# A change to a kernel

A Trainium2 kernel in raw Bass. Each change is traced through the code before it is run; then its result is given, and at the end why.

## The inputs

From the reference program:

~~~python
kernel_name = 'mk_prb_d2_jaxref_r8_92b0a2'
~~~

The reference program's inputs, by name, type and shape:

~~~text
L0_attn_x: float32 [1, 2048, 128]
L0_attn_norm_weight: float32 [128]
L0_attn_Wk: float32 [64, 128]
L0_attn_Wv: float32 [128, 128]
L0_attn_Wq: float32 [64, 128]
L0_attn_eta: float32 [64]
L0_attn_Wout: float32 [128, 128]
L0_ffn_w_gate: float32 [128, 16]
L0_ffn_w_noise: float32 [128, 16]
L0_ffn_W1: float32 [16, 128, 256]
L0_ffn_b1: float32 [16, 256]
L0_ffn_W2: float32 [16, 256, 128]
L0_ffn_b2: float32 [16, 128]
L1_attn_wq: float32 [1, 128, 128]
L1_attn_wk: float32 [1, 128, 128]
L1_attn_wv: float32 [1, 128, 128]
L1_attn_wo: float32 [128, 128]
L1_ffn_w1_w: float32 [512, 128]
L1_ffn_w1_s: float32 [512]
L1_ffn_w2_w: float32 [512, 128]
L1_ffn_w2_s: float32 [512]
L1_ffn_h1_w: float32 [512, 512]
L1_ffn_h1_s: float32 [512]
L1_ffn_h2_w: float32 [512, 512]
L1_ffn_h2_s: float32 [512]
L1_ffn_w3_w: float32 [128, 512]
L1_ffn_w3_s: float32 [128]
~~~

## The kernel

This version passes the check below. Parts that the changes do not touch are left out, as marked.

~~~python
from contextlib import ExitStack
import numpy as np
import concourse.bass as bass
from concourse import mybir
ALU = mybir.AluOpType
ACT = mybir.ActivationFunctionType
AX = mybir.AxisListType
F32 = mybir.dt.float32
I32 = mybir.dt.int32
F16, BF16 = mybir.dt.float16, mybir.dt.bfloat16
P = 128
T, D = 2048, 128
NT = T // P
F = 64
HALF = 16
S = T // HALF
L = 2 * HALF
W = S
LAST = S - 2
SH = S // 2
N = float(F * D)
BANK = 512
EPS_LN, EPS_RMS, ETA_MIN = 1e-5, 1e-6, 1e-6
# ... lines 24 to 31 left out
LIMIT = 2.0 ** 15
C_ID, C_CAUSAL, C_ONES, C_END = 0, 128, 256, 384
PAD = 30
RW = PAD + L + 4
R_G, R_T, R_Q, R_CD, R_D, R_C, R_R, R_B, R_S, R_P, R_E = 0, 1, 2, 5, 6, 9, 10, 13, 14, 15, 16
SCAN = R_E + 1
# ... lines 38 to 44 stand in the diff
SET = 13
ACT_HIGH = 12
WT_TILE = 9
def shape_constants():
    c = np.zeros((P, C_END), np.float32)
    i = np.arange(P)
    c[:, C_ID:C_ID + P] = np.eye(P)
    c[:, C_CAUSAL:C_CAUSAL + P] = np.where(i[None, :] > i[:, None], -1e30, 0.0)
    c[:, C_ONES:C_ONES + P] = 1.0
    return c
class Order:
    def __init__(self, engine, semaphore):
        self.engine, self.semaphore, self.n, self.offset = engine, semaphore, 0, 0
    def did(self, instruction):
        instruction.then_inc(self.semaphore, 1)
        self.n += 1
        return self.n
    def need(self, n):
        self.engine.wait_ge(self.semaphore, n + self.offset)
def program(nc, a, out):
    with ExitStack() as ctx:
# ... lines 66 to 72 left out
        con = sb("con", [P, C_END])
        ident = con[:, C_ID:C_ID + P]
        ones = con[:, C_ONES:C_ONES + P]
# ... lines 76 to 85 left out
        st = sb("st", [P, NT, 6])
        mv = sb("mv", [P, NT, 2])
        lnt = sb("lnt", [P, 7, NT])
# ... lines 89 to 127 left out
        lane = take(10 * L).rearrange("p (r t) -> p r t", t=L)
        VB, MM, KD, FD, M2, MR, MZ, WJ, T0, T1 = range(10)
# ... lines 130 to 133 left out
        AL = take(2 * L).rearrange("p (j k) -> p j k", k=2)
        sc = take(7)
        rh, bound, agree = sc[:, 0:2], sc[:, 2:3], sc[:, 3:4]
        gcol, negm, rhb = sc[0:L, 4:5], sc[0:L, 5:6], sc[:, 6:7]
        wts, c0, c1 = take(L), take(HALF), take(L)
        U_LAST, UW, WM = (take(F)[0:L] for _ in range(3))
# ... lines 140 to 165 left out
        ident_b, causal_b = (second(P // 2).bitcast(BF16) for _ in range(2))
        qT1, kT1 = second(T), second(T)
        V1 = second(T).rearrange("p (n e) -> p n e", n=NT)
# ... lines 169 to 196 left out
        PS = ctx.enter_context(nc.psum_tensor("PS", [P, 8, BANK], F32))
# ... lines 198 to 211 left out
        xnt_done, xnt_act, eh_done, eh_act = (sem(n) for n in ("xnt_done", "xnt_act", "eh_done", "eh_act"))
        q_done, qphi_act, q_ready = sem("q_done"), sem("qphi_act"), sem("q_ready")
        last_done, last_act, mrow_ready = (sem(n) for n in ("last_done", "last_act", "mrow_ready"))
# ... lines 215 to 217 left out
        gcol_done, rh_ready, rhb_done, rhb_act, uw_ready, mw_done, mw_act = (
            sem(n) for n in ("gcol_done", "rh_ready", "rhb_done", "rhb_act", "uw_ready", "mw_done", "mw_act"))
        c0_ready, shift_done, agree_ready, count_done, flag_set = (sem(n) for n in ("c0_ready", "shift_done", "agree_ready", "count_done", "flag_set"))
        ao_done, x1_ready = sem("ao_done"), sem("x1_ready")
        token_ready, state_ready, pred_done, d2_ready, ss_done, s_ready = (
            sem(n) for n in ("token_ready", "state_ready", "pred_done", "d2_ready", "ss_done", "s_ready"))
        rows_ready, sum_done, sq_rows_ready, sq_done, var_s_ready, sd_s_ready = (
            sem(n) for n in ("rows_ready", "sum_done", "sq_rows_ready", "sq_done", "var_s_ready", "sd_s_ready"))
        gmt_done, gmt_act, gmw_done, gmw_act = (sem(n) for n in ("gmt_done", "gmt_act", "gmw_done", "gmw_act"))
        tab_in, small_in, h_in = sem("tab_in"), sem("small_in"), [sem(f"h_in{i}") for i in range(2)]
        var2_ready, sd2_ready, shift_ready, xn2_act, xn2_dve, xt2_done, xt2_act = (
            sem(n) for n in ("var2_ready", "sd2_ready", "shift_ready", "xn2_act", "xn2_dve", "xt2_done", "xt2_act"))
        wvo_done, wvo_act, turn_done, skip_done, skip_act, rope_dve, turned_dve, turned_pool = (
            sem(n) for n in ("wvo_done", "wvo_act", "turn_done", "skip_done", "skip_act", "rope_dve", "turned_dve", "turned_pool"))
        v1_done, v1_act = sem("v1_done"), sem("v1_act")
# ... lines 233 to 237 left out
        scales_ready, mask_act = sem("scales_ready"), sem("mask_act")
# ... lines 239 to 244 left out
        def bank(b, rows=P, cols=BANK):
            return PS[0:rows, b, 0:cols]
# ... lines 247 to 274 left out
        def values_in(engine, ch):
            engine.wait_ge(vt_act, min(ch, 1) + 1)
            if ch >= 2:
                engine.wait_ge(vt_dve, ch - 1)
# ... lines 279 to 310 left out
        def general_path(engine, run):
            engine.wait_ge(flag_set, 1)
            agreed = engine.value_load(flag[0:1, 0:1], min_val=0, max_val=1)
            with engine.If(agreed == 0):
                run()
# ... lines 316 to 321 left out
        def _(pe):
            mm, tr = nc.tensor.matmul, nc.tensor.transpose
            def keep_warm(n, b):
                for _ in range(n):
                    mm(PS[:, b, :], warm[:, 0:P], warm[:, :], start=True, stop=True)
            pe.wait_ge(warm_set, 1)
            keep_warm(9, 7)
            pe.wait_ge(x_in[1], 16)
            keep_warm(4, 7)
            pe.wait_ge(var_ready, 1)
            keep_warm(3, 7)
            pe.wait_ge(early_in, 16 * 4)
            def turned_in(h):
                for n in range(8 * h, 8 * h + 8):
                    pe.wait_ge(xr_ready, n + 1)
                    i = tr(PS[:, n // 4, (n % 4) * P:(n % 4 + 1) * P], XR[:, n, :], ident)
                    if n % 4 == 3:
                        i.then_inc(xrt_done, 1)
            def values(ch):
                (pe.wait_ge(xrt_act, ch + 1) if ch < 3 else pe.wait_ge(xrt_dve, 1))
                mm(bank(ch), wvT[:, :], xrT[:, ch * BANK:(ch + 1) * BANK], start=True, stop=True).then_inc(v_done, 1)
            def keys(g):
                for h in range(2):
                    ch = 2 * g + h
                    i = mm(PS[F * h:F * h + F, 4 + g, :], wkT[:, :], xrT[:, ch * BANK:(ch + 1) * BANK], start=True, stop=True)
# ... lines 347 to 392 left out
            for b, (r0, cnt) in enumerate(LANE_RUNS):
                for r in range(r0, r0 + cnt):
                    i = tr(PS[0:W, b, (r - r0) * 3 * L:(r - r0 + 1) * 3 * L], G[0:3 * L, (r - 1) % (HALF + 1), 0:W], ident[0:3 * L, 0:3 * L])
                i.then_inc(lanes_done, 1)
            pe.wait_ge(late_in, 32)
            for b in range(2):
                for hf in range(2):
                    ch = 2 * b + hf
                    i = mm(PS[64 * hf:64 * hf + F, 4 + b, :], wqT[:, :], xrT[:, ch * BANK:(ch + 1) * BANK], start=True, stop=True)
            i.then_inc(q_done, 1)
            pe.wait_ge(xn_ready, NT)
            for n in range(NT):
                if n % 4 == 0:
                    pe.wait_ge(lanes_act, n // 4 + 1)
                i = tr(PS[:, n // 4, (n % 4) * P:(n % 4 + 1) * P], xn[:, n, :], ident)
                if n % 4 == 3:
                    i.then_inc(xnt_done, 1)
            tr(PS[0:L, 7, 0:F], KU[F:P, SH - 2, 1, :], con[F:P, C_ID + F:C_ID + P])
# ... lines 411 to 423 stand in the diff
                b = BEHIND_BANK[k]
                if k == 0:
                    pe.wait_ge(tables_ready, 1)
                if k == 2:
                    pe.wait_ge(sb_ready, 1)
# ... lines 429 to 435 left out
                elif k == 2:
# ... lines 437 to 447 left out
            for j in range(FAR):
                pe.wait_ge(fp_ready, j + 1)
                mm(PS[:, FAR_BANK, j * HALF:(L - 1) * HALF], ident, FPf[j % N_FP][:, 0:(L - 1 - j) * HALF], start=(j == 0), stop=(j == FAR - 1)).then_inc(far_done, 1)
# ... lines 451 to 456 left out
            def expert_output(c):
                whole = PS[:, c, :]
                mm(whole, ident, x[:, 4 * c:4 * c + 4, :].rearrange("p n d -> p (n d)"), start=True, stop=False)
                mm(whole, ident, xn[:, 4 * c:4 * c + 4, :].rearrange("p n d -> p (n d)"), start=False, stop=False)
                mm(whole, con[0:1, C_ONES:C_ONES + P], b2e[0:1, :].unsqueeze(1).broadcast_to([1, 4, D]), start=False, stop=False)
# ... lines 462 to 464 left out
            def memory_output(two, first, end):
                for k in range(first, end):
                    for c in (2 * two, 2 * two + 1):
                        h0 = F * (c % 2)
                        i = mm(PS[:, c, k * P:(k + 1) * P], QT[h0:h0 + F, (4 * two + k) * P:(4 * two + k + 1) * P], MW[h0:h0 + F, :], start=False, stop=(k == 3))
                        if k == 3:
                            i.then_inc(ao_done, 1)
            for j in range(FAR + 1, L):
# ... lines 473 to 495 stand in the diff
                    pe.wait_ge(token_ready, t + 1)
                    mm(PS[:, 4, 0:1], MS, kt, start=True, stop=True)
                    mm(PS[:, 5, 0:D], ones, DIAG, start=True, stop=True).then_inc(pred_done, 1)
                    pe.wait_ge(d2_ready, t + 1)
                    mm(PS[:, 6, 0:1], ones, d2, start=True, stop=True).then_inc(ss_done, 1)
# ... lines 501 to 505 left out
                tr(PS[:, 4, 0:F], MS, con[0:F, C_ID:C_ID + F]).then_inc(gmt_done, 1)
                pe.wait_ge(gmt_act, 1)
                mm(PS[0:F, 7, 0:D], MT, woutT[:, :], start=True, stop=True).then_inc(gmw_done, 1)
                pe.wait_ge(gmw_act, 2)
                for c in range(4):
                    expert_output(c)
                for two in range(2):
# ... lines 513 to 522 stand in the diff
            def normed(c):
                b = 4 * ((c + 1) % 2)
                pe.wait_ge(xn2_act, 2 * c + 2)
                pe.wait_ge(xn2_dve, 2 * c + 2)
                if c >= 2:
                    pe.wait_ge(xt2_act, c - 1)
                for n in range(4 * c, 4 * c + 4):
                    i = tr(PS[:, b, (n % 4) * P:(n % 4 + 1) * P], xn[:, n, :], ident)
                i.then_inc(xt2_done, 1)
            def projected(c):
                b = 4 * ((c + 1) % 2)
                xc = xT[:, c * BANK:(c + 1) * BANK]
                pe.wait_ge(xt2_act, c + 1)
                if c >= 2:
                    pe.wait_ge(rope_dve, 2 * c - 2)
                mm(bank(b + 2), wturn, xc, start=True, stop=True).then_inc(turn_done, 1)
                mm(bank(b + 3), wswap, xc, start=True, stop=True).then_inc(turn_done, 1)
# ... lines 540 to 543 left out
                mm(bank(b + 1), wskip, xc, start=True, stop=True).then_inc(skip_done, 1)
            def values(c):
                b = (4, 0, 5, 1)[c]
                pe.wait_ge(*((xt2_act, c + 3) if c < 2 else (skip_act, 2 * c + 2)))
                for n in range(4 * c, 4 * c + 4):
                    i = mm(PS[:, b, (n % 4) * P:(n % 4 + 1) * P], xT[:, n * P:(n + 1) * P], WVO, start=True, stop=True)
                i.then_inc(v1_done, 1)
# ... lines 551 to 572 left out
            def scores(t):
                if t % 4 == 0:
# ... lines 575 to 577 left out
                    pe.wait_ge(v1_act, max(t // 4 + 1, 2))
                if t == 0:
                    pe.wait_ge(mask_act, 2)
                if t == FULL:
                    pe.wait_ge(hA_ready, PER * FULL)
                for gi, c, cnt in groups_of(t):
# ... lines 584 to 588 left out
                    if last:
                        i = mm(PS[:, k, (cnt - 1) * P:cnt * P], ident_b, causal_b, start=False, stop=True)
                    i.then_inc(s_done, 1)
            def turn_round(t, gi, c, cnt):
# ... lines 593 to 595 left out
                for b in range(c, c + cnt):
                    i = tr(PS[:, 4 + gi % 2, (b - c) * P:(b - c + 1) * P], Pr[t % 2][:, b * P:(b + 1) * P], ident)
                i.then_inc(pt_done, 1)
            def weighted(t, gi, c, cnt):
# ... lines 600 to 602 left out
                for b in range(c, c + cnt):
                    i = mm(PS[:, 7, (t % 4) * D:(t % 4 + 1) * D], PT[t % 2][:, b * P:(b + 1) * P], V1[:, b, :], start=(b == 0), stop=(b == t))
                if c + cnt > t:
                    i.then_inc(pv_done, 1)
            for t in range(NT + 1):
# ... lines 608 to 612 left out
                if t < NT:
                    if t == 0:
                        pe.wait_ge(skip_act, 8)
                        pe.wait_ge(rope_dve, 8)
                        pe.wait_ge(v1_act, 4)
# ... lines 618 to 630 left out
            for layer, (wH, wL, sH, sL, done, read) in enumerate(((h1H, h1L, hAH, hAL, g1_done, g1_act), (h2H, h2L, hBH, hBL, g2_done, g2_act))):
                for ch in range(4):
                    cols = slice(ch * BANK, (ch + 1) * BANK)
                    (pe.wait_ge(low_ready, 4 * ch + 4) if layer else pe.wait_ge(gate_low, NU // 4 * (ch + 1)))
                    for m in range(HT4):
                        u = 4 * ch + m
                        if u >= 8:
                            pe.wait_ge(read, u - 7)
                        elif layer:
                            pe.wait_ge(g1_act, 8 + u + 1)
                        for k in range(HT4):
                            mm(bank(u % 8), wH[:, k, m * P:(m + 1) * P], sH[:, k, cols], start=(k == 0), stop=False)
                            i = mm(bank(u % 8), wL[:, k, m * P:(m + 1) * P], sL[:, k, cols], start=False, stop=(k == HT4 - 1))
                        i.then_inc(done, 1)
            for n in range(NT):
# ... lines 646 to 649 left out
                if n == 12:
                    pe.wait_ge(fits_ready, 1)
                    mm(PS[0:1, 7, 0:1], fits, con[:, C_ONES:C_ONES + 1], start=True, stop=True).then_inc(fits_done, 1)
# ... lines 653 to 658 left out
            def network():
                pe.wait_ge(gw_in, 32)
                pe.wait_ge(out_ready, 4)
                with pe.Fori(0, 4) as c:
                    xc = xT[:, bass.ds(c * BANK, BANK)]
                    for m in range(HT4):
                        mm(bank(m), w1T[:, m * P:(m + 1) * P], xc, start=True, stop=True)
                        mm(bank(4 + m), w2T[:, m * P:(m + 1) * P], xc, start=True, stop=True).then_inc(gz_done, 1)
                    for b0, w, src in ((0, h1G, gA), (4, h2G, gB)):
                        (pe.wait_ge(ga_ready, c * HT4 + HT4) if b0 == 0 else pe.wait_ge(gb_ready, c * 2 * HT4 + HT4))
                        for m in range(HT4):
                            for k in range(HT4):
                                i = mm(bank(b0 + m), w[:, k, m * P:(m + 1) * P], src[:, k, :], start=(k == 0), stop=(k == HT4 - 1))
# ... lines 672 to 680 left out
        def _(act):
            f = nc.scalar.activation
            o = Order(act, act_order)
            act.dma_start(con[:], a["shape_constants"]).then_inc(early_in, 16)
            act.dma_start(wkT[:], a["WkT"]).then_inc(early_in, 16)
            act.dma_start(wvT[:], a["WvT"]).then_inc(early_in, 16)
            def deviations_in(h):
                act.wait_ge(var_ready, h + 1)
                f(lnt[:, 0:2, 8 * h:8 * h + 8], lnt[:, 0:2, 8 * h:8 * h + 8], ACT.Sqrt).then_inc(sd_ready, 1)
            def values_out(ch):
                act.wait_ge(v_done, ch + 1)
                f(VT[:, ch * BANK:(ch + 1) * BANK], bank(ch), ACT.Copy).then_inc(vt_act, 1)
            def values_gram(r):
                b, s0, cnt = V_RUNS[r]
                act.wait_ge(vgram_done, r + 1)
                f(G[2 * L:3 * L, :, s0:s0 + cnt].rearrange("p j s -> p s j"), PS[0:L, b, 0:cnt * (HALF + 1)].rearrange("p (s j) -> p s j", s=cnt),
                  ACT.Copy).then_inc(vgram_act, 1)
            deviations_in(0)
            act.wait_ge(early_in, 16 * 4)
            for b in range(2):
                act.wait_ge(xrt_done, b + 1)
                f(xrT[:, b * BANK:(b + 1) * BANK], bank(b), ACT.Copy, scale=normw[:, 0:1]).then_inc(xrt_act, 1)
# ... lines 703 to 706 left out
            def keys(g):
                act.wait_ge(k_done, g + 1)
                e = KE[:, g * BANK:(g + 1) * BANK]
                o.need(o.did(f(e, bank(4 + g), ACT.Relu, scale=-1.0)))
                f(e, e, ACT.Exp, scale=-1.0).then_inc(kphi_act, 1)
            def scaled_keys(g):
                c0, c1 = K2 * g, K2 * (g + 1)
# ... lines 714 to 716 left out
                f(KU[:, c0:c1, 1, 0:HALF], KU[:, c0:c1, 0, 0:HALF], ACT.Copy, scale=etac[:, 0:1]).then_inc(ku_act, 1)
                f(KU[:, c0:c1 - 1, 1, HALF:L], KU[:, c0 + 1:c1, 0, 0:HALF], ACT.Copy, scale=etac[:, 0:1]).then_inc(ku_act, 1)
            def next_keys(h, g):
                c = K2 * (g + h)
                h0, h1 = slice(F * h, F * h + F), slice(F * (1 - h), F * (1 - h) + F)
                f(KU[h0, K2 * (g + 1) - 1, 0, HALF:L], KU[h1, c, 0, 0:HALF], ACT.Copy).then_inc(ku_act, 1)
                f(KU[h0, K2 * (g + 1) - 1, 1, HALF:L], KU[h1, c, 0, 0:HALF], ACT.Copy, scale=etac[h1, 0:1]).then_inc(ku_act, 1)
            def keys_gram(r):
                act.wait_ge(gram_done, r + 1)
                for h in range(2):
                    i = f(*gram_lanes(r, h), ACT.Copy)
# ... lines 728 to 730 left out
            f(xrT[:, 2 * BANK:3 * BANK], bank(2), ACT.Copy, scale=normw[:, 0:1]).then_inc(xrt_act, 1)
# ... lines 732 to 744 left out
            for b, (r0, cnt) in enumerate(LANE_RUNS):
                act.wait_ge(lanes_done, b + 1)
                f(CC[:, 0:3, r0:r0 + cnt, :], PS[0:W, b, 0:cnt * 3 * L].rearrange("p (j q t) -> p q j t", q=3, t=L), ACT.Copy).then_inc(lanes_act, 1)
            zq = PS[:, 4:6, :].rearrange("p b c -> p (b c)")
            act.wait_ge(q_done, 1)
            f(QT, zq, ACT.Relu).then_inc(qphi_act, 1)
            n = o.did(f(QE, zq, ACT.Relu, scale=-1.0))
            o.need(n)
            f(QE, QE, ACT.Exp, scale=-1.0).then_inc(qphi_act, 1)
            def surprise(j):
                return SG[:, j, 0:R_E].rearrange("p (r k) -> p r k", k=4)[:, :, 1:4]
            act.wait_ge(set_once, SET)
            act.wait_ge(lanes_act, 1)
            f(surprise(0), CC[:, 2, 1, 0:1].unsqueeze(2).broadcast_to([W, 4, 3]), ACT.Sqrt).then_inc(g_ready, 1)
            for ch in range(4):
                act.wait_ge(xnt_done, ch + 1)
                f(xT[:, ch * BANK:(ch + 1) * BANK], bank(ch), ACT.Copy).then_inc(xnt_act, 1)
            act.wait_ge(last_done, 1)
            f(U_LAST, PS[0:L, 7, 0:F], ACT.Copy).then_inc(last_act, 1)
# ... lines 764 to 770 stand in the diff
            act.wait_ge(moe_in, 64)
            for u in range(8 - EH_LATE):
                hidden(u // 4, u % 4)
            def behind(k):
                act.wait_ge(behind_done, k + 1)
                b = BEHIND_BANK[k]
                if k < 2:
                    j0, j1 = ((0, 10), (10, HALF))[k]
                    f(Cr[:, HALF + j0:HALF + j1, 1:4, HALF:L], PS[:, b, 0:(j1 - j0) * 3 * HALF].rearrange("p (j r c) -> p j r c", r=3, c=HALF), ACT.Copy).then_inc(behind_act, 1)
                elif k == 2:
                    n = HALF * HALF
                    f(CC[:, 0, HALF + 1:L + 1, HALF:L], PS[:, b, 0:n].rearrange("p (j t) -> p j t", t=HALF), ACT.Copy).then_inc(behind_act, 1)
                    f(ST[:, R_G, PAD + HALF:PAD + L], PS[:, b, n:n + HALF], ACT.Copy).then_inc(behind_act, 1)
                    f(ST[:, R_CD:R_B + 1:4, PAD + HALF:PAD + L], PS[:, b, n + HALF:n + 4 * HALF].rearrange("p (r t) -> p r t", r=3), ACT.Copy).then_inc(behind_act, 1)
                    f(VS[:, :, HALF:L], PS[:, b, n + 4 * HALF:n + 6 * HALF].rearrange("p (r t) -> p r t", r=2), ACT.Copy).then_inc(behind_act, 1)
                else:
                    n0 = BANK * (k - 3)
                    n1 = min(n0 + BANK, NEAR)
                    f(OJN[1][:, n0:n1], PS[:, b, 0:n1 - n0], ACT.Copy).then_inc(behind_act, 1)
            for j in range(L):
# ... lines 791 to 795 left out
                if j < L - 1:
                    f(ST[:, R_E, PAD + j + 1:PAD + j + 2], of_scan(R_E), ACT.Copy, scale=EPS_LN)
                    act.wait_ge(alpha_ready, j + 1)
                    act.wait_ge(h_ready, j + 1)
                    f(surprise(j + 1), HS[:, j + 1:j + 2].unsqueeze(2).broadcast_to([W, 4, 3]), ACT.Sqrt,
                      scale=of_scan(R_D), bias=AL[:, j, 1:2]).then_inc(g_ready, 1)
                if j < EH_LATE:
                    hidden((8 - EH_LATE + j) // 4, (8 - EH_LATE + j) % 4)
                if j == SB_AT:
                    act.wait_ge(b_ready, 1)
                    f(SB[:, 0:HALF], lane[:, T0, 0:HALF], ACT.Sqrt).then_inc(sb_ready, 1)
                for k in BEHIND_AT.get(j - 1, ()):
                    behind(k)
                if j == FAR:
                    act.wait_ge(far_done, FAR)
                    f(Y[:, FAR:L - 1, HALF:L], PS[:, FAR_BANK, FAR * HALF:(L - 1) * HALF].rearrange("p (l t) -> p l t", t=HALF), ACT.Copy).then_inc(far_act, 1)
            act.wait_ge(wvo_done, 1)
            f(WVO, PS[:, 7, 0:D], ACT.Copy).then_inc(wvo_act, 1)
            act.wait_ge(rhb_done, 1)
            f(rhb, PS[:, 6, HALF:HALF + 1], ACT.Copy).then_inc(rhb_act, 1)
            act.wait_ge(mw_done, 1)
            act.wait_ge(rhb_act, 1)
            for h0 in (0, F):
                f(MW[h0:h0 + F, :], PS[0:F, 7, 0:D], ACT.Copy, scale=rhb[0:F, :]).then_inc(mw_act, 1)
            def general():
                with act.Fori(0, T) as t:
                    act.wait_ge(ss_done, t + 1)
                    f(sp_, PS[:, 6, 0:1], ACT.Sqrt).then_inc(s_ready, 1)
                    act.wait_ge(var_s_ready, t + 1)
                    f(sd, var, ACT.Sqrt).then_inc(sd_s_ready, 1)
                act.wait_ge(gmt_done, 1)
                f(MT, PS[:, 4, 0:F], ACT.Copy).then_inc(gmt_act, 1)
                act.wait_ge(gmw_done, 1)
# ... lines 829 to 835 stand in the diff
                f(x[:, 4 * b:4 * b + 4, :].rearrange("p n d -> p (n d)"), bank(b), ACT.Copy).then_inc(x1_ready, 1)
            def deviations(c):
                piece = slice(4 * c, 4 * c + 4)
                act.wait_ge(var2_ready, c + 1)
                f(lnt[:, 1, piece], lnt[:, 0, piece], ACT.Sqrt).then_inc(sd2_ready, 1)
            def normed(c):
                act.wait_ge(x1_ready, max(c + 1, 2))
                act.wait_ge(shift_ready, c + 1)
                for n in range(4 * c, 4 * c + 2):
                    f(xn[:, n, :], x[:, n, :], ACT.Identity, scale=lnt[:, 1, n:n + 1], bias=lnt[:, 6, n:n + 1]).then_inc(xn2_act, 1)
            def transposed(c):
                act.wait_ge(xt2_done, c + 1)
                f(xT[:, c * BANK:(c + 1) * BANK], bank(4 * ((c + 1) % 2)), ACT.Copy).then_inc(xt2_act, 1)
            def high(c):
                f(xH[:, c * BANK:(c + 1) * BANK], xT[:, c * BANK:(c + 1) * BANK], ACT.Copy).then_inc(xh_act, 1)
            first_block(1)
            deviations(0)
            first_block(0)
            normed(0)
            first_block(2)
            deviations(1)
            transposed(0)
            first_block(3)
# ... lines 859 to 866 stand in the diff
            for c in range(4):
                b = 4 * ((c + 1) % 2)
                cols = slice(c * BANK, (c + 1) * BANK)
                act.wait_ge(skip_done, c + 1)
                f(qT1[0:ROT, cols], PS[0:ROT, b + 1, :], ACT.Copy).then_inc(skip_act, 1)
# ... lines 872 to 884 stand in the diff
                act.wait_ge(z_done, u + 1)
                if u == 0:
                    act.wait_ge(scales_ready, 2)
                if u >= 3:
                    act.wait_ge(hA_ready, u - 2)
                f(TH[u % 3], PS[:, GATE_BANK[u], 0:ZC], ACT.Tanh, scale=s1h[:, u % HT4:u % HT4 + 1]).then_inc(tanh_ready, 1)
            def weights(i):
# ... lines 892 to 901 left out
                if i >= 2:
# ... lines 903 to 905 left out
                    f(wH, w, ACT.Copy).then_inc(w16_ready, 1)
                    f(wL, w, ACT.Copy, scale=1.0 / LOW).then_inc(w16_ready, 1)
            def turned_back(t):
                for gi, c, cnt in groups_of(t):
                    act.wait_ge(pt_done, gi + 1)
                    f(PT[t % 2][:, c * P:(c + cnt) * P], PS[:, 4 + gi % 2, 0:cnt * P], ACT.Copy).then_inc(pt_act, 1)
                    yield
            for t in range(NT + 1):
# ... lines 914 to 918 left out
                if t < NT:
# ... lines 920 to 922 left out
                    for k, (gi, c, cnt) in enumerate(groups_of(t)):
                        if k >= 1:
                            next(copies, None)
                        f(Pr[t % 2][:, c * P:(c + cnt) * P], PS[:, SCORE_BANK[gi], 0:cnt * P], ACT.Exp,
                          scale=1.0 / D, bias=nbs[:, t:t + 1], accum_out=rsums[:, gi:gi + 1]).then_inc(p_ready, 1)
                for _ in copies:
                    pass
                for u in GATE_EARLY[t]:
                    if u < ACT_HIGH:
                        act.wait_ge(hA_ready, u + 1)
                        f(hAH[:, u % HT4, u // HT4 * ZC:(u // HT4 + 1) * ZC], ZA[u % NZ], ACT.Copy).then_inc(gate_high, 1)
# ... lines 934 to 937 left out
            for layer, (s_, done, read) in enumerate(((sh1, g1_done, g1_act), (sh2, g2_done, g2_act))):
# ... lines 939 to 941 left out
                for u in range(4 * HT4):
                    piece = 4 * HT4 * layer + u
                    act.wait_ge(done, u + 1)
                    high = (hBH, hAH)[layer][:, u % HT4, u // HT4 * BANK:(u // HT4 + 1) * BANK]
                    if piece >= 4:
                        act.wait_ge(rest_ready, piece - 3)
                    f(FP[u % 4], bank(u % 8), ACT.Gelu, scale=s_[:, u % HT4:u % HT4 + 1])
                    f(high, bank(u % 8), ACT.Gelu, scale=s_[:, u % HT4:u % HT4 + 1]).then_inc(read, 1)
            def network():
                with act.Fori(0, 4) as c:
                    for m in range(HT4):
                        act.wait_ge(gz_done, c * HT4 + m + 1)
                        f(gT[:, m, :], bank(m), ACT.Tanh, scale=s1h[:, m:m + 1]).then_inc(gt_ready, 1)
                    for i, (b0, dst, s_) in enumerate(((0, gB, sh1), (4, gC, sh2))):
                        for m in range(HT4):
                            act.wait_ge(gh_done, c * 2 * HT4 + i * HT4 + m + 1)
                            f(dst[:, m, :], bank(b0 + m), ACT.Gelu, scale=s_[:, m:m + 1]).then_inc(gb_ready, 1)
            network_general_path(act, network)
        @block.gpsimd
        def _(pool):
# ... lines 962 to 973 left out
            nc.gpsimd.memset(ST[:, R_E, PAD:PAD + 1], EPS_LN).then_inc(set_once, 1)
            for ch in range(4):
                values_in(pool, ch)
                nc.gpsimd.tensor_copy(VX[:, 32 * ch:32 * ch + 32, 0:HALF], VT[:, ch * BANK:(ch + 1) * BANK].rearrange("p (s i) -> p s i", i=HALF)).then_inc(vx_ready, 1)
            def low_part(low, value, high, rest, cols):
                o.need(o.did(tt(rest, value, high, ALU.subtract)))
# ... lines 980 to 987 left out
            for c in range(4):
                cols = slice(c * BANK, (c + 1) * BANK)
                pool.wait_ge(rope_dve, 2 * c + 2)
                tt(kT1[ROT:P, cols], TURN[c % 2][ROT:P, 0, :], TURN[c % 2][ROT:P, 1, :], ALU.add).then_inc(turned_pool, 1)
# ... lines 992 to 1022 left out
        def _(dve):
# ... lines 1024 to 1033 left out
            def variances_in(h):
# ... lines 1035 to 1039 left out
                v.tensor_scalar(lnt[:, 1, 8 * h:8 * h + 8], mv[:, 8 * h:8 * h + 8, 1], 1.0 + EPS_RMS, EPS_RMS * EPS_LN, ALU.mult, ALU.add).then_inc(var_ready, 1)
            def rms_normed(h):
# ... lines 1042 to 1044 left out
                for n in range(8 * h, 8 * h + 8):
                    v.tensor_scalar(XR[:, n, :], x[:, n, :], mv[:, n, 0:1], lnt[:, 1, n:n + 1], ALU.subtract, ALU.mult).then_inc(xr_ready, 1)
# ... lines 1047 to 1064 left out
            def values(ch):
                dve.wait_ge(v_done, ch + 1)
                v.tensor_copy(VT[:, ch * BANK:(ch + 1) * BANK], bank(ch)).then_inc(vt_dve, 1)
            def keys(g):
                c0, c1 = K2 * g, K2 * (g + 1)
                z = bank(4 + g).rearrange("p (c i) -> p c i", i=HALF)
                dve.wait_ge(kphi_act, g + 1)
                v.scalar_tensor_tensor(out=KU[:, c0:c1, 0, 0:HALF], in0=z, scalar=0.0, in1=KE[:, c0 * HALF:c1 * HALF].rearrange("p (c i) -> p c i", i=HALF),
                                       op0=ALU.max, op1=ALU.add).then_inc(k_ready, 1)
                if g == 0:
                    dve.wait_ge(early_in, 16 * 4)
                    dve.wait_ge(xrt_done, 4)
                    v.tensor_scalar(xrT[:, 3 * BANK:T], bank(3), normw[:, 0:1], None, ALU.mult).then_inc(xrt_dve, 1)
                dve.wait_ge(k_ready, g + 1)
                v.tensor_copy(KU[:, c0:c1 - 1, 0, HALF:L], KU[:, c0 + 1:c1, 0, 0:HALF]).then_inc(ku_ready, 1)
                for h in range(2):
                    h0 = slice(F * h, F * h + F)
                    v.tensor_scalar(UX[h0, c0:c1, h, 0:HALF], KU[h0, c0:c1, 0, 0:HALF], etac[h0, 0:1], None, ALU.mult).then_inc(ku_ready, 1)
# ... lines 1083 to 1086 left out
            for n in range(NT):
                v.tensor_scalar(xn[:, n, :], x[:, n, :], mv[:, n, 0:1], lnt[:, 0, n:n + 1], ALU.subtract, ALU.mult).then_inc(xn_ready, 1)
# ... lines 1089 to 1096 left out
            SQUARE = [W, HALF, L]
# ... lines 1098 to 1110 left out
            v.tensor_scalar(R[MM], R[FD], 1.0 / N, None, ALU.mult).then_inc(mrow_ready, 1)
# ... lines 1112 to 1130 left out
            did(v.scalar_tensor_tensor(out=Cr[:, 0:HALF, 1, 0:L - 1], in0=TA[:, :, 1:L], scalar=-2.0, in1=O2[:, :, 1:L], op0=ALU.mult, op1=ALU.add))
            need(bv)
            c1_ = did(v.scalar_tensor_tensor(out=Cr[:, 0:HALF, 3, :], in0=TB, scalar=2.0 / N, in1=O3, op0=ALU.mult, op1=ALU.add))
# ... lines 1134 to 1143 left out
            for j in range(HALF - 2):
                n = HALF - 2 - j
                sh = [W, n + 1, n]
                i = v.tensor_tensor(near(0, j), VC[:, j, j:HALF - 1].unsqueeze(2).broadcast_to(sh), aT[:, j, j + 2:HALF].unsqueeze(1).broadcast_to(sh), ALU.mult)
                (i.then_inc(near_ready, 1) if j == HALF - 3 else did(i))
            def far_shape(j):
                return [W, L - 1 - j, HALF]
# ... lines 1151 to 1157 left out
            for j in range(L):
# ... lines 1159 to 1171 left out
                v.tensor_tensor_scan(ST[:, R_P, c:c + 2 * SCAN - 1:2], SG[:, j, :], ST[:, :, PAD + j], 0.0, ALU.mult, ALU.add).then_inc(scan_ready, 1)
                if j == L - 1:
                    break
                if nb > 0:
                    tail = (j // HALF + 1) * HALF
                    later = Y[:, j:tail - 1, j + 2:tail]
                    added = did(v.scalar_tensor_tensor(out=later, in0=near(j // HALF, jb), scalar=sg, in1=later, op0=ALU.mult, op1=ALU.add))
                if FAR < j < HALF:
                    later = Y[:, j:L - 1, HALF:L]
                    added = did(v.scalar_tensor_tensor(out=later, in0=OJF[j - FAR], scalar=sg, in1=later, op0=ALU.mult, op1=ALU.add))
                if j == FAR:
                    ga = did(v.tensor_tensor(GA, aT[:, 0:FAR, HALF:L], SG[:, 0:FAR, 1:2].broadcast_to([W, FAR, HALF]), ALU.mult))
                dve.wait_ge(scan_ready, j + 1)
                alpha = did(v.scalar_tensor_tensor(out=AL[:, j, 0:1], in0=of_scan(R_R), scalar=of_scan(R_R), in1=of_scan(R_Q), op0=ALU.mult, op1=ALU.add))
# ... lines 1186 to 1193 left out
                v.scalar_tensor_tensor(out=AL[:, j, 1:2], in0=of_scan(R_E), scalar=VJ[:, j + 1:j + 2], in1=AL[:, j, 0:1], op0=ALU.mult, op1=ALU.add).then_inc(alpha_ready, 1)
                if j == FAR:
                    dve.wait_ge(far_act, 1)
                    later = Y[:, j:L - 1, HALF:L]
                    added = did(v.scalar_tensor_tensor(out=later, in0=OJF[j - FAR], scalar=sg, in1=later, op0=ALU.mult, op1=ALU.add))
# ... lines 1199 to 1202 left out
                    summed = did(v.tensor_reduce(ST[:, R_Q, PAD + HALF - 1:PAD + L - 1], GY.rearrange("p l t -> p t l"), AX.X, ALU.add))
# ... lines 1204 to 1208 left out
                formed = did(v.scalar_tensor_tensor(out=rows, in0=Cr[:, j, :, j + 1:L], scalar=sg, in1=rows, op0=ALU.mult, op1=ALU.add))
# ... lines 1210 to 1215 left out
                if Q_AT <= j < Q_AT + 8:
                    if j == Q_AT:
                        dve.wait_ge(qphi_act, 2)
                    part = slice((j - Q_AT) * P, (j - Q_AT + 1) * P)
                    v.tensor_tensor(QT[:, part], QT[:, part], QE[:, part], ALU.add).then_inc(q_ready, 1)
            dve.wait_ge(gcol_done, 1)
            dve.wait_ge(last_act, 4)
            did(v.tensor_copy(gcol, PS[0:L, 5, 0:1]))
# ... lines 1224 to 1234 stand in the diff
            did(v.tensor_tensor(c1[0:W - 1, HALF:L], c1[0:W - 1, HALF:L], PS[0:W - 1, 5, HALF:2 * HALF], ALU.subtract))
            last()
            did(v.tensor_reduce(bound, c1, AX.X, ALU.add, apply_absolute_value=True))
            last()
            v.tensor_scalar(agree, bound, TOLERANCE, None, ALU.is_le).then_inc(agree_ready, 1)
            dve.wait_ge(count_done, 1)
            v.tensor_scalar(flag[:, :], PS[0:1, 5, 1:2], W - 1.5, None, ALU.is_ge).then_inc(flag_set, 1)
            def general():
                lo = Order(dve, loop_order)
                for g in range(2):
                    for h in range(2):
                        ch = 2 * g + h
                        lo.did(v.tensor_copy(KF[:, ch * BANK:(ch + 1) * BANK].rearrange("p (c i) -> p c i", i=HALF), KU[F * h:F * h + F, K2 * g:K2 * (g + 1), 0, 0:HALF]))
                v.memset(MS, 0.0).then_inc(state_ready, 1)
                lo.need(lo.n)
                n0 = lo.n
                per = 8
                with dve.Fori(0, T) as t:
                    lo.offset = t * per
                    dve.wait_ge(state_ready, t + 1)
                    lo.did(v.tensor_copy(vt, VT[:, bass.ds(t, 1)]))
                    n = lo.did(v.tensor_copy(kt, KF[:, bass.ds(t, 1)]))
                    lo.need(n)
                    v.tensor_scalar(DIAG, ident, vt, None, ALU.mult).then_inc(token_ready, 1)
                    dve.wait_ge(pred_done, t + 1)
                    n = lo.did(v.tensor_tensor(dv_, vt, PS[:, 4, 0:1], ALU.subtract))
                    lo.need(n)
                    v.tensor_tensor(d2, dv_, dv_, ALU.mult).then_inc(d2_ready, 1)
                    dve.wait_ge(s_ready, t + 1)
                    n = lo.did(v.scalar_tensor_tensor(out=su, in0=kt, scalar=sp_[0:F, :], in1=etac[0:F, :], op0=ALU.mult, op1=ALU.mult))
                    lo.need(n)
                    n = lo.did(v.scalar_tensor_tensor(out=MS, in0=PS[0:F, 5, 0:D], scalar=su, in1=MS, op0=ALU.mult, op1=ALU.add))
                    lo.need(n)
                    v.tensor_reduce(rs, MS, AX.X, ALU.add).then_inc(rows_ready, 1)
                    dve.wait_ge(sum_done, t + 1)
                    n = lo.did(v.tensor_scalar(mean, PS[0:F, 7, 0:1], 1.0 / N, None, ALU.mult))
                    lo.need(n)
                    n = lo.did(v.tensor_scalar(MS, MS, mean, None, ALU.subtract))
                    lo.need(n)
                    v.tensor_tensor_reduce(out=MQ, in0=MS, in1=MS, scale=1.0, scalar=0.0, op0=ALU.mult, op1=ALU.add, accum_out=r2).then_inc(sq_rows_ready, 1)
                    dve.wait_ge(sq_done, t + 1)
                    v.tensor_scalar(var, PS[0:F, 7, 1:2], 1.0 / N, EPS_LN, ALU.mult, ALU.add).then_inc(var_s_ready, 1)
                    dve.wait_ge(sd_s_ready, t + 1)
                    n = lo.did(v.reciprocal(rinv_, sd))
# ... lines 1279 to 1299 stand in the diff
                    did(v.bn_stats(st[:, n, :], x[:, n, :]))
            def variances(c):
                need(o.n)
                for n in range(4 * c, 4 * c + 4):
                    did(v.bn_aggr(mv[:, n, :], st[:, n, :]))
                need(o.n)
                v.tensor_scalar(lnt[:, 0, 4 * c:4 * c + 4], mv[:, 4 * c:4 * c + 4, 1], EPS_LN, None, ALU.add).then_inc(var2_ready, 1)
            def shifts(c):
                piece = slice(4 * c, 4 * c + 4)
                dve.wait_ge(sd2_ready, c + 1)
                need(did(v.reciprocal(lnt[:, 1, piece], lnt[:, 1, piece])))
                v.scalar_tensor_tensor(out=lnt[:, 6, piece], in0=mv[:, piece, 0], scalar=-1.0, in1=lnt[:, 1, piece], op0=ALU.mult, op1=ALU.mult).then_inc(shift_ready, 1)
            def normed(c):
# ... lines 1313 to 1318 stand in the diff
                if c < 3:
                    statistics(c + 1)
                    variances(c + 1)
            dve.wait_ge(small_in, 16 * 13)
            v.tensor_scalar(s1h, s1, 0.5, None, ALU.mult).then_inc(scales_ready, 1)
            v.scalar_tensor_tensor(out=s12, in0=s1, scalar=0.5, in1=s2, op0=ALU.mult, op1=ALU.mult).then_inc(scales_ready, 1)
            need(did(v.tensor_tensor(s12a, s1, s2, ALU.mult)))
            v.tensor_reduce(sums[:, 0:1], s12a, AX.X, ALU.add, apply_absolute_value=True).then_inc(sums_ready, 1)
            v.tensor_reduce(sums[:, 1:2], sh1, AX.X, ALU.add, apply_absolute_value=True).then_inc(sums_ready, 1)
            dve.wait_ge(tab_in, 32)
            for c in range(4):
                b = 4 * ((c + 1) % 2)
                cols = slice(c * BANK, (c + 1) * BANK)
                if c >= 2:
                    dve.wait_ge(turned_pool, c - 1)
                    dve.wait_ge(turned_dve, c - 1)
                dve.wait_ge(turn_done, 2 * c + 1)
                v.tensor_tensor(TURN[c % 2][:, 0, :], bank(b + 2), cosT[:, cols], ALU.mult).then_inc(rope_dve, 1)
                dve.wait_ge(turn_done, 2 * c + 2)
# ... lines 1338 to 1347 stand in the diff
                if u:
                    dve.wait_ge(hA_ready, u)
                if u >= NZ:
                    dve.wait_ge(gate_low, u - NZ + 1)
                need(did(v.scalar_tensor_tensor(out=ZG, in0=TH[u % 3], scalar=1.0, in1=PS[:, GATE_BANK[u], 0:ZC], op0=ALU.add, op1=ALU.mult)))
                v.scalar_tensor_tensor(out=ZA[u % NZ], in0=PS[:, GATE_BANK[u], ZC:2 * ZC], scalar=s12[:, m:m + 1], in1=ZG,
# ... lines 1354 to 1359 left out
            for t in range(NT + 1):
# ... lines 1361 to 1379 left out
                if t:
# ... lines 1381 to 1383 left out
                    if g1 > g0:
                        total = rsum[:, t - 1:t]
                        need(did(v.tensor_reduce(total, rsums[:, g0:g1 + 1], AX.X, ALU.add)))
                    need(did(v.reciprocal(rinv[:, t - 1:t], total)))
                    dve.wait_ge(pv_done, t)
                    v.scalar_tensor_tensor(out=x[:, t - 1, :], in0=PS[:, 7, ((t - 1) % 4) * D:((t - 1) % 4 + 1) * D], scalar=rinv[:, t - 1:t],
                                           in1=x[:, t - 1, :], op0=ALU.mult, op1=ALU.add).then_inc(pv_read, 1)
# ... lines 1391 to 1405 left out
            for piece in range(2 * 4 * HT4):
                ch, m = piece // HT4 % 4, piece % HT4
                high = (hBH, hAH)[piece // (4 * HT4)][:, m, ch * BANK:(ch + 1) * BANK]
# ... lines 1409 to 1411 left out
                v.tensor_tensor(RP[m], FP[m], high, ALU.subtract).then_inc(rest_ready, 1)
                dve.wait_ge(rest_ready, piece + 1)
                v.tensor_scalar((hBL, hAL)[piece // (4 * HT4)][:, m, ch * BANK:(ch + 1) * BANK], RP[m], LOW, None, ALU.mult).then_inc(low_ready, 1)
            for b in range(4):
# ... lines 1416 to 1420 left out
                need(did(v.tensor_tensor(w.rearrange("p (n e) -> p n e", n=4), bank(b).rearrange("p (n e) -> p n e", n=4),
                                         s3.unsqueeze(1).broadcast_to([P, 4, D]), ALU.mult)))
                xb = x[:, 4 * b:4 * b + 4, :].rearrange("p n d -> p (n d)")
                v.tensor_tensor(fin[:, 4 * b:4 * b + 4, :].rearrange("p n d -> p (n d)"), xb, w, ALU.add).then_inc(out_ready, 1)
            def network():
                xf, ff = x[:, :, :].rearrange("p n d -> p (n d)"), fin[:, :, :].rearrange("p n d -> p (n d)")
                dve.wait_ge(out_sem, 64)
                with dve.Fori(0, 4) as c:
                    for m in range(HT4):
                        dve.wait_ge(gt_ready, c * HT4 + m + 1)
                        v.scalar_tensor_tensor(out=gz[:, m, :], in0=gT[:, m, :], scalar=1.0, in1=bank(m), op0=ALU.add, op1=ALU.mult).then_inc(net_order, 1)
                        dve.wait_ge(net_order, c * (HT4 + 1) + m + 1)
                        v.scalar_tensor_tensor(out=gA[:, m, :], in0=bank(4 + m), scalar=s12[:, m:m + 1], in1=gz[:, m, :],
                                               op0=ALU.mult, op1=ALU.mult).then_inc(ga_ready, 1)
                    dve.wait_ge(gy_done, c + 1)
                    v.tensor_tensor(ysc[:, 0:BANK].rearrange("p (n e) -> p n e", n=4), bank(0).rearrange("p (n e) -> p n e", n=4),
                                    s3.unsqueeze(1).broadcast_to([P, 4, D]), ALU.mult).then_inc(net_order, 1)
                    dve.wait_ge(net_order, c * (HT4 + 1) + HT4 + 1)
                    v.tensor_tensor(ff[:, bass.ds(c * BANK, BANK)], xf[:, bass.ds(c * BANK, BANK)], ysc[:, 0:BANK], ALU.add).then_inc(gy_read, 1)
# ... lines 1440 to 1470 left out
~~~

## The check

Each version is built for the chip and then run in the instruction-level simulator with its race detector on. The run must end, and the outputs must be finite and agree with the reference within bounds. A version can fail by a data race, a semaphore race, a deadlock, NaN or inf, wrong values, a read of memory that it has not written, or a refusal by the build. The simulator fills memory that was never written with NaN and refuses most reads of bytes that still belong to an earlier tile.

## Change 1, to the kernel above

~~~diff
--- before.py
+++ after.py
@@ -38,7 +38,7 @@
 FAR = 13
 FAR_BANK = 4
 N_FP = 3
-EH_LATE = 6
+EH_LATE = 5
 SB_AT = 3
 Q_AT = 16
 EO_AT = (14, 18, 21, 25)
@@ -411,13 +411,17 @@
             mm(PS[0:L, 7, F:F + D], VT[:, T - L:T], woutT[:, :], start=True, stop=True)
             mm(PS[0:L, 7, F + D:F + 2 * D], ones[:, 0:L], woutT[:, :], start=True, stop=True).then_inc(last_done, 1)
             pe.wait_ge(mrow_ready, 1)
-            mm(PS[0:L, 6, 0:1], lane[:, MM, :], con[:, C_ID + LAST:C_ID + LAST + 1], start=True, stop=True).then_inc(last_done, 1)
+            mm(PS[0:L, 7, F + 2 * D:F + 2 * D + 1], lane[:, MM, :], con[:, C_ID + LAST:C_ID + LAST + 1], start=True, stop=True).then_inc(last_done, 1)
+            keep_warm(8, 6)
             pe.wait_ge(moe_in, 64)
-            pe.wait_ge(xnt_act, 4)
-            pe.wait_ge(last_act, 4)
-            pe.wait_ge(qphi_act, 2)
             for h in range(2):
                 for ch in range(4):
+                    if h == 0:
+                        pe.wait_ge(xnt_act, ch + 1)
+                    if (h, ch) == (0, 0):
+                        pe.wait_ge(qphi_act, 2)
+                    if (h, ch) == (0, 3):
+                        pe.wait_ge(last_act, 4)
                     mm(bank((4, 0)[h] + ch), w1e[:, h * P:(h + 1) * P], xT[:, ch * BANK:(ch + 1) * BANK], start=True, stop=True).then_inc(eh_done, 1)
             def behind(k):
                 sh = con[:, C_ID + 1:C_ID + 1 + P]
@@ -473,23 +477,22 @@
                 pe.wait_ge(scan_ready, j + 1)
                 if j in EO_AT:
                     expert_output(EO_AT.index(j))
-                elif EO_AT[-1] + 2 < j < L - 1:
+                elif EO_AT[-1] + 2 < j < L - 2:
                     keep_warm(3, 4)
             pe.wait_ge(g_ready, L)
             mm(PS[0:L, 5, 0:1], SG[:, :, 1], con[:, C_ID + LAST:C_ID + LAST + 1], start=True, stop=True).then_inc(gcol_done, 1)
             keep_warm(1, 4)
             pe.wait_ge(rh_ready, 1)
             mm(PS[:, 6, HALF:HALF + 1], con[:, C_ID + LAST:C_ID + LAST + 1].broadcast_to([P, P]), rh[:, 1:2], start=True, stop=True).then_inc(rhb_done, 1)
+            pe.wait_ge(c0_ready, 1)
+            mm(PS[0:W - 1, 5, HALF:2 * HALF], con[0:W, C_ID + 1:C_ID + W], c0, start=True, stop=True).then_inc(shift_done, 1)
             pe.wait_ge(uw_ready, 2)
             pe.wait_ge(wvo_act, 1)
             mm(PS[0:F, 7, 0:D], UW, VW, start=True, stop=False)
             mm(PS[0:F, 7, 0:D], WM, WSUM, start=False, stop=True).then_inc(mw_done, 1)
-            pe.wait_ge(c0_ready, 1)
-            mm(PS[0:W - 1, 5, HALF:2 * HALF], con[0:W, C_ID + 1:C_ID + W], c0, start=True, stop=True).then_inc(shift_done, 1)
-            keep_warm(2, 4)
-            def agreed():
-                pe.wait_ge(agree_ready, 1)
-                mm(PS[0:1, 5, 1:2], agree[0:W - 1, :], con[0:W - 1, C_ONES:C_ONES + 1], start=True, stop=True).then_inc(count_done, 1)
+            keep_warm(1, 4)
+            pe.wait_ge(agree_ready, 1)
+            mm(PS[0:1, 5, 1:2], agree[0:W - 1, :], con[0:W - 1, C_ONES:C_ONES + 1], start=True, stop=True).then_inc(count_done, 1)
             def general():
                 with pe.Fori(0, T) as t:
                     pe.wait_ge(state_ready, t + 1)
@@ -513,10 +516,8 @@
                     memory_output(two, 0, 4)
             pe.wait_ge(mw_act, 2)
             pe.wait_ge(q_ready, 8)
-            memory_output(0, 0, 2)
-            agreed()
-            memory_output(0, 2, 4)
-            memory_output(1, 0, 4)
+            for two in range(2):
+                memory_output(two, 0, 4)
             keep_warm(4, 4)
             general_path(pe, general)
             keep_warm(2, 4)
@@ -764,7 +765,7 @@
             f(VW, PS[0:L, 7, F:F + D], ACT.Copy).then_inc(last_act, 1)
             f(WSUM, PS[0:L, 7, F + D:F + 2 * D], ACT.Copy).then_inc(last_act, 1)
             act.wait_ge(last_done, 2)
-            f(negm, PS[0:L, 6, 0:1], ACT.Copy, scale=-1.0).then_inc(last_act, 1)
+            f(negm, PS[0:L, 7, F + 2 * D:F + 2 * D + 1], ACT.Copy, scale=-1.0).then_inc(last_act, 1)
             def hidden(h, ch):
                 act.wait_ge(eh_done, 4 * h + ch + 1)
                 f(HT[:, h, ch * BANK:(ch + 1) * BANK], bank((4, 0)[h] + ch), ACT.Relu, bias=b1e[:, h:h + 1]).then_inc(eh_act, 1)
@@ -829,7 +830,6 @@
                 for h0 in (0, F):
                     f(MW[h0:h0 + F, :], PS[0:F, 7, 0:D], ACT.Copy).then_inc(gmw_act, 1)
                 act.wait_ge(ao_done, 8)
-                act.wait_ge(var_s_ready, T + 1)
             general_path(act, general)
             def first_block(b):
                 act.wait_ge(ao_done, b + 1)
@@ -859,8 +859,8 @@
             normed(1)
             deviations(2)
             normed(2)
+            transposed(1)
             deviations(3)
-            transposed(1)
             normed(3)
             transposed(2)
             f(small[:, 38:39], lnt[:, 0, 12:13], ACT.Tanh)
@@ -872,13 +872,16 @@
                 f(kT1[0:ROT, cols], PS[ROT:P, b + 1, :], ACT.Copy).then_inc(skip_act, 1)
                 if c == 0:
                     transposed(3)
+                if c == 2:
+                    act.wait_ge(xt2_act, 1)
+                    high(0)
+                    f(ident_b, ident, ACT.Copy).then_inc(mask_act, 1)
+                    f(causal_b, con[:, C_CAUSAL:C_CAUSAL + P], ACT.Copy).then_inc(mask_act, 1)
+            act.wait_ge(v1_act, 2)
+            for c in range(2, 4):
+                act.wait_ge(v1_done, c + 1)
+                f(V1[:, 4 * c:4 * c + 4, :].rearrange("p n d -> p (n d)"), bank((4, 0, 5, 1)[c]), ACT.Copy).then_inc(v1_act, 1)
             act.wait_ge(xt2_act, 4)
-            high(0)
-            f(ident_b, ident, ACT.Copy).then_inc(mask_act, 1)
-            f(causal_b, con[:, C_CAUSAL:C_CAUSAL + P], ACT.Copy).then_inc(mask_act, 1)
-            for c in range(2):
-                act.wait_ge(v1_done, c + 1)
-                f(V1[:, 4 * c:4 * c + 4, :].rearrange("p n d -> p (n d)"), bank((4, 0)[c]), ACT.Copy).then_inc(v1_act, 1)
             for c in range(1, 4):
                 high(c)
             def tanh(u):
@@ -1224,11 +1227,11 @@
             dve.wait_ge(h_ready, L)
             v.reciprocal(rh, HS[:, HALF:L + 1:HALF]).then_inc(rh_ready, 1)
             last()
-            v.tensor_scalar(UW, U_LAST, gcol, None, ALU.mult).then_inc(uw_ready, 1)
-            v.tensor_scalar(WM, con[0:L, C_ONES:C_ONES + F], gcol, negm, ALU.mult, ALU.mult).then_inc(uw_ready, 1)
             dve.wait_ge(rh_ready, 1)
             dve.wait_ge(sb_ready, 1)
             v.scalar_tensor_tensor(out=c0, in0=SG[:, 0:HALF, 1], scalar=rh[:, 0:1], in1=SB[:, 0:HALF], op0=ALU.mult, op1=ALU.mult).then_inc(c0_ready, 1)
+            v.tensor_scalar(UW, U_LAST, gcol, None, ALU.mult).then_inc(uw_ready, 1)
+            v.tensor_scalar(WM, con[0:L, C_ONES:C_ONES + F], gcol, negm, ALU.mult, ALU.mult).then_inc(uw_ready, 1)
             cc = did(v.scalar_tensor_tensor(out=c1, in0=SG[:, :, 1], scalar=rh[:, 1:2], in1=SB, op0=ALU.mult, op1=ALU.mult))
             need(cc)
             dve.wait_ge(shift_done, 1)
@@ -1279,21 +1282,14 @@
                     lo.need(n)
                     v.tensor_scalar(MS, MS, rinv_, None, ALU.mult).then_inc(state_ready, 1)
                     assert lo.n == n0 + per
-                lo.offset = (T - 1) * per
                 dve.wait_ge(state_ready, T + 1)
                 dve.wait_ge(ao_done, 8)
-                first_variances(lo).then_inc(var_s_ready, 1)
-            def first_variances(order):
+            general_path(dve, general)
+            def first_variances():
+                dve.wait_ge(ao_done, 1)
                 for n in range(4):
-                    order.did(v.bn_stats(st[:, n, :], PS[:, 0, n * D:(n + 1) * D]))
-                order.need(order.n)
-                for n in range(4):
-                    order.did(v.bn_aggr(mv[:, n, :], st[:, n, :]))
-                order.need(order.n)
-                return v.tensor_scalar(lnt[:, 0, 0:4], mv[:, 0:4, 1], EPS_LN, None, ALU.add)
-            dve.wait_ge(ao_done, 1)
-            first_variances(o).then_inc(var2_ready, 1)
-            general_path(dve, general)
+                    did(v.bn_stats(st[:, n, :], PS[:, 0, n * D:(n + 1) * D]))
+                variances(0)
             def statistics(b):
                 dve.wait_ge(x1_ready, b if b == 1 else b + 1)
                 for n in range(4 * b, 4 * b + 4):
@@ -1313,6 +1309,7 @@
                 dve.wait_ge(x1_ready, max(c + 1, 2))
                 for n in range(4 * c + 2, 4 * c + 4):
                     v.tensor_scalar(xn[:, n, :], x[:, n, :], mv[:, n, 0:1], lnt[:, 1, n:n + 1], ALU.subtract, ALU.mult).then_inc(xn2_dve, 1)
+            first_variances()
             for c in range(4):
                 shifts(c)
                 normed(c)
@@ -1338,10 +1335,9 @@
                 v.tensor_tensor(TURN[c % 2][:, 1, :], bank(b + 3), sinT[:, cols], ALU.mult).then_inc(rope_dve, 1)
                 dve.wait_ge(rope_dve, 2 * c + 2)
                 v.tensor_tensor(qT1[ROT:P, cols], TURN[c % 2][0:ROT, 0, :], TURN[c % 2][0:ROT, 1, :], ALU.add).then_inc(turned_dve, 1)
-            dve.wait_ge(v1_act, 2)
-            for c in range(2, 4):
+            for c in range(2):
                 dve.wait_ge(v1_done, c + 1)
-                v.tensor_copy(V1[:, 4 * c:4 * c + 4, :].rearrange("p n d -> p (n d)"), bank((4, 0, 5, 1)[c])).then_inc(v1_act, 1)
+                v.tensor_copy(V1[:, 4 * c:4 * c + 4, :].rearrange("p n d -> p (n d)"), bank((4, 0)[c])).then_inc(v1_act, 1)
             def gate(u):
                 m, c = u % HT4, u // HT4
                 dve.wait_ge(tanh_ready, u + 1)
~~~

### Trace

1. Hunks in the diff's order:
 - `EH_LATE` goes 6 to 5. This moves one `hidden` call ahead of ACT's token loop.
 - PE: the mean column goes from bank 6 column 0 to bank 7 column 64+256 = 320. `keep_warm(8, 6)` is added. The waits on `xnt_act`, `last_act`, `qphi_act` are spread over the `eh` matmuls.
 - PE: the warm range ends at j < 30. The `c0` shift matmul into bank 5 moves before the `UW` matmuls. The count matmul becomes inline, and `memory_output` becomes one loop.
 - ACT: `negm` reads bank 7 column 320. The wait `var_s_ready, T + 1` goes. `transposed(1)` precedes `deviations(3)`. `high(0)` and the masks move into the skip loop at c == 2. ACT copies V1 pieces 2 and 3.
 - DVE: `UW`, `WM` come after `c0`. `first_variances` runs after the general path. DVE copies V1 pieces 0 and 1.

2. `EH_LATE` = 5. Before the loop u = 0, 1, 2. In the loop u = 3 + j for j = 0..4, which gives 3..7. All eight pieces occur once and in order, so `eh_act` still reaches 8. Every count arrives no later in ACT's program than before, and each needs only `eh_done` u+1, which PE issues without waiting on the token loop.

3. Operands of the mean column: output rows 0:32, one fp32 at column 320. The earlier contents are `U_LAST` in 0:64, `VW` in 64:192, `WSUM` in 192:320. Columns 0..319 are full and 320 is free, within 512. `start=True` clears written-bits over the bank but no data, and the three earlier groups are closed, so none is later accumulated.

4. Can ACT read bank 7 while PE writes column 320? ACT waits `last_done` 1 and reads columns 0:64, 64:192, 192:320. PE, after `last_done` 1, waits only `mrow_ready` and writes column 320 in the same bank and quadrant. No printed wait makes PE stay behind those three reads, and ACT waits `last_done` 2 only after them. The bytes are disjoint, but the Trainium skill's PSUM page says a TensorE write and a ScalarE read on one bank and quadrant at the same time collide.

5. How near are they in time? After `lanes_act`, ACT has three passes over 1024 columns (two Relu and one Exp, near 1 us each), `surprise(0)`, and four 512-column copies. The last copy waits `xnt_done` 4, the transposes just before `last_done` 1. PE needs `mrow_ready`, from a short row operation on DVE after the 16 `xn` normalisations that PE already awaited. If ACT is the later engine, as its load suggests, the one-column write has long landed. The lines between (1089 to 1110) are not shown, so overlap stays possible but not established. There is no byte overlap for an ordering check based on addresses. This remains open as a risk.

6. `keep_warm(8, 6)` writes all of bank 6. `negm` no longer reads there, and `eh` piece h=0, ch=2 overwrites it from the same engine in order. The passing code already wrote bank 6 at this point, though only on rows 0:32. Older readers of the other rows lie in omitted lines.

7. Spread waits, run by hand:
 - (0,0): `xnt_act` 1 and `qphi_act` 2, then bank 4. QT and QE read banks 4 and 5, both finished at 2.
 - (0,1): `xnt_act` 2, bank 5, covered by the same wait.
 - (0,2): `xnt_act` 3, bank 6, no reader.
 - (0,3): `xnt_act` 4 and `last_act` 4, then bank 7, after the `negm` read.
 - (1,0)..(1,3): banks 0..3, whose xT copies are complete at `xnt_act` 4.
 Is there a cycle? ACT reaches `last_act` 4 needing only `last_done` 2, issued earlier by PE. These waits close.

8. DVE tail. `last()` waits for the `gcol` copy. `rh_ready` 1 and `sb_ready` 1 precede `c0`. `UW` and `WM` read `gcol`, `U_LAST` and `negm`, covered by `last()` and `last_act` 4. PE waits `c0_ready` before `uw_ready` 2, and DVE produces them in that order without any wait between. The shift write to bank 5 follows DVE's read of column 0, since `c0` comes after `last()`. No circular wait appears.

9. Count matmul: PE waits `agree_ready` after posting `shift_done`, while DVE needs `shift_done` for the subtraction, then posts `agree_ready`. Bank 5 column 1 is written after DVE's bank 5 read. DVE waits `count_done` before `flag_set`. `memory_output` still gives four `ao_done` increments, banks 0, 1, 2, 3.

10. `first_variances` after `general_path(dve, general)`: on the fast path `ao_done` 1 covers bank 0. ACT copies bank 1, then `deviations(0)` waits `var2_ready` 1, which follows all bank 0 statistics, then `first_block(0)` reads bank 0, so the two readers are separated. On the general path DVE waits `ao_done` 8 first and computes statistics on the final bank. The removed `var_s_ready` T+1 increment and its wait go together.

11. `transposed(1)` needs `xt2_done` 2, hence `xn2_act` 4 and `xn2_dve` 4. ACT has run `normed(1)`, and DVE's `shifts(1)` needs `sd2_ready` 2, posted by `deviations(1)`. Nothing there needs `deviations(3)`.

12. V1: DVE reads banks 4 and 0 at `v1_done` 1 and 2 and raises `v1_act` to 2. ACT waits 2, then reads banks 5 and 1 and raises it to 4. Do increments mix? The wait on 2 separates the engines. PE's `values(2)` and `values(3)` wait `skip_act` 6 and 8, both posted in ACT's loop before its V1 wait. PE's `v1_act, 4` remains attainable. DVE's rope loop precedes its V1 copies and waits on no `v1_act`.

13. At c == 2, `high(0)` waits `xt2_act` 1. By then ACT has issued `transposed(3)`, so xT columns 0:512 are written. `mask_act` still reaches 2 before scores. Whether `xH` or the masks alias a buffer read by the last projection rests on omitted lines.

14. Weighing: the semaphore counts, buffers and values trace through. The riskiest new access is the bank 7 column 320 write beside ACT's three reads. No line orders it, and only timing and disjoint bytes separate it. The forecast is a pass, with a PSUM bank conflict as the main alternative.

Verdict before the run: it passes the check (chance of passing: 62 in 100).

### Result

The version failed with a data race.

~~~text
PsumBankConflict: PSUM bank conflict (core 0): Activation READ(PS) and the earlier PE WRITE(PS) both use PSUM bank 7, partitions 0-31, and nothing orders them: the earlier instruction is PE instruction #273 and engine Activation is only synchronized with PE instructions through #272.
Prior Instruction I-432 :  PE Matmult wait:S[mrow_ready]>=1 out=[dt.float32@PS_set+3904:[[4096, 32], [1, 1]]] in=[dt.float32@con_set+126:[[384, 128], [1, 1]], dt.float32@arena_set+37898:[[45000, 128], [1, 32]]] start_tensor_calc=True stop_tensor_calc=True tile_size=(128, 32) tile_position=(0, 0)  update:S[last_done]++1
Current Instruction I-2071 : ACT Activation wait:S[last_done]>=1 out=[dt.float32@arena_set+38978:[[45000, 32], [1, 64]]] in=[dt.float32@PS_set+3584:[[4096, 32], [1, 64]], 0, 1, 0] func=ActivationFunctionType.Copy  update:S[last_act]++1
~~~

## Trying a fix

Step 4 found it: PE #273, I-432, writes bank 7 column 320, and I-2071 is the `U_LAST` read there, ordered only through #272. The `VW` and `WSUM` reads are equally exposed. Waiting `last_act` 3 beside eh piece (0,3) orders all three and leaves earlier pieces free.

~~~diff
--- before.py
+++ after.py
@@ -412,5 +412,4 @@
             mm(PS[0:L, 7, F + D:F + 2 * D], ones[:, 0:L], woutT[:, :], start=True, stop=True).then_inc(last_done, 1)
             pe.wait_ge(mrow_ready, 1)
-            mm(PS[0:L, 7, F + 2 * D:F + 2 * D + 1], lane[:, MM, :], con[:, C_ID + LAST:C_ID + LAST + 1], start=True, stop=True).then_inc(last_done, 1)
             keep_warm(8, 6)
             pe.wait_ge(moe_in, 64)
@@ -422,4 +421,6 @@
                         pe.wait_ge(qphi_act, 2)
                     if (h, ch) == (0, 3):
+                        pe.wait_ge(last_act, 3)
+                        mm(PS[0:L, 7, F + 2 * D:F + 2 * D + 1], lane[:, MM, :], con[:, C_ID + LAST:C_ID + LAST + 1], start=True, stop=True).then_inc(last_done, 1)
                         pe.wait_ge(last_act, 4)
                     mm(bank((4, 0)[h] + ch), w1e[:, h * P:(h + 1) * P], xT[:, ch * BANK:(ch + 1) * BANK], start=True, stop=True).then_inc(eh_done, 1)
~~~

ACT reaches `last_act` 3 with `last_done` 1 alone, so the column write follows all three reads; its `last_done` 2 then releases `negm`, whose `last_act` 4 releases eh piece (0,3). The counts stay 2 and 4, and no cycle closes. `last_done` 2 now also stands behind `moe_in`, which likely depends on nothing here. The main risk is a second fault in the change's other moves, hidden so far, perhaps behind left-out lines. Chance of passing: 77 in 100.

The patched version passed the check.

The run confirms that the detector accepts the patched version; it was not run on a chip. The patch cures the fault: `last_act` 3 puts the column write behind all three reads. It gives up the early mean column, which now also stands behind `moe_in`, `qphi_act` and three `eh` matmuls, so `negm` does too. Moving `act.wait_ge(last_done, 2)` above the `U_LAST` copy would also order the pair. The change's other hunks were not tested alone.

## Why change 1 failed

The deciding rule is in the message and in the Trainium skill's PSUM page: accesses by two engines to one bank and 32-partition quadrant need an order, whatever the addresses. In the kernel before change 1 the column lay in bank 6, apart from these reads, so `last_done` 1 was enough for them.

On a chip an overlap would raise `PSUM_COLLISION` and could give wrong read data. How often the two meet in time is not run.

The trace in hindsight. Step 4 found the exact pair: "No printed wait makes PE stay behind those three reads." Step 5 then kept it only as an open risk, on an estimate of engine load, and with "There is no byte overlap for an ordering check based on addresses." That assumed a checker which compares bytes and lets timing order events. The message does name the PE write as the earlier access, as the estimate had it, and still reports a conflict: an order in time is not a semaphore order. The stated check lists a race detector, and the page cited in step 4 requires guarding by bank and quadrant, not by address. Step 14 repeated "only timing and disjoint bytes separate it" and still forecast a pass.

Step 5 also leaned on omitted lines to call the overlap "not established". Those lines could settle it only by an order between the two engines, such as a wait on `last_act` ahead of the `mrow_ready` increment, and the message shows that there was none. Step 3's column arithmetic, 64 + 256 = 320, is right.

To carry over. When an access moves into a PSUM bank and quadrant that another engine reads or writes, look for semaphore waits, direct or in a chain, that order it against each of those accesses, in either direction; disjoint columns or a favourable time estimate do not replace them.
